# A change to a kernel

A Trainium2 kernel in raw Bass. Each change is traced through the code before it is run; then its result is given, and at the end why.

## The inputs

From the reference program:

~~~python
kernel_name = 'mk_adaln_d2_jaxref_r8_f9ac0c'
~~~

The reference program's inputs, by name, type and shape:

~~~text
L0_attn_J: float32 [4, 1024, 128]
L0_attn_W_Q: float32 [128, 128]
L0_attn_W_K: float32 [128, 128]
L0_attn_gamma: float32 [128]
L0_attn_beta: float32 [128]
L0_ffn_gate_w: float32 [8, 128]
L0_ffn_gate_b: float32 [8]
L0_ffn_w1: float32 [8, 128, 512]
L0_ffn_b1: float32 [8, 512]
L0_ffn_w2: float32 [8, 512, 128]
L0_ffn_b2: float32 [8, 128]
L0_c: float32 [4, 128]
L0_wmod: float32 [128, 768]
L1_attn_W_emb: float32 [2048, 128]
L1_attn_W_anchor: float32 [64, 64]
L1_attn_W_out: float32 [128, 1024]
L1_attn_b_out: float32 [128]
L1_ffn_w1_w: float32 [512, 128]
L1_ffn_w1_s: float32 [512]
L1_ffn_w2_w: float32 [512, 128]
L1_ffn_w2_s: float32 [512]
L1_ffn_h1_w: float32 [512, 512]
L1_ffn_h1_s: float32 [512]
L1_ffn_h2_w: float32 [512, 512]
L1_ffn_h2_s: float32 [512]
L1_ffn_w3_w: float32 [128, 512]
L1_ffn_w3_s: float32 [128]
L1_c: float32 [4, 128]
L1_wmod: float32 [128, 768]
~~~

## The kernel

This version passes the check below. Parts that the changes do not touch are left out, as marked.

~~~python
import itertools
from contextlib import ExitStack
import concourse.bass as bass
from concourse import mybir
ALU = mybir.AluOpType
ACT = mybir.ActivationFunctionType
F32 = mybir.dt.float32
F32R = mybir.dt.float32r
I32 = mybir.dt.int32
U32 = mybir.dt.uint32
X = mybir.AxisListType.X
B, N, D = 4, 1024, 128
T = N // 128
G, GT = 2, 4
GW = GT * 128
E, HC = 8, 4
# ... lines 17 to 22 left out
NT = (B * N * TOP_K + E * (GW - 1)) // GW
DUMMY = E * REGION
NCOL = 9
C1A0, SA0, C1B0, SB0, GA1, GABO, C1B1, SB1, GBS3 = range(NCOL)
NROW = 5
R_GG, R_GBETA, R_GB0, R_C1A1, R_SA1 = range(NROW)
# ... lines 29 to 33 left out
    def __init__(self, sem, jobs, by=1):
        self.sem, self.jobs, self.by = sem, list(jobs), by
        self.at = {job: i for i, job in enumerate(self.jobs)}
# ... lines 37 to 43 left out
    def raise_(self, job):
        assert self.jobs[self.raised % len(self.jobs)] == job, (job, self.jobs[self.raised % len(self.jobs)])
        self.raised += 1
        return self.sem, self.by
class Once:
    def __init__(self, sem, jobs):
        self.sem, self.jobs = sem, list(jobs)
        self.at = {job: i for i, job in enumerate(self.jobs)}
        self.raised = 0
    def done(self, job):
        return self.sem, self.at[job] + 1
    def raise_(self, job):
        assert self.jobs[self.raised] == job, (job, self.jobs[self.raised])
        self.raised += 1
        return self.sem, 1
def build(nc, ins, out):
    ctx = ExitStack()
    with ctx:
        def sb(name, shape, dt=F32):
            return ctx.enter_context(nc.sbuf_tensor(name, shape, dt))
        def sem(name):
            return ctx.enter_context(nc.semaphore(name))
        def f(ap):
            return ap.bitcast(F32)
        xa = sb("xa", [128, B, T, 128])
# ... lines 69 to 74 left out
        onehot = sb("onehot", [32, 1024], F32R)
        rows = sb("rows", [128, B, NROW, 128])
        modt = sb("modt", [128, B, NCOL])
        ident = sb("ident", [128, 128])
        wwt = sb("wwt", [128, 128])
        ltri = sb("ltri", [128, 128], F32R)
        ones_r = sb("ones_r", [128, 128], F32R)
# ... lines 82 to 86 left out
        fs = sb("fs", [128, 4 * HC + 1])
        neghalf = sb("neghalf", [128, T])
        jv = sb("jv", [128, 32])
# ... lines 90 to 102 left out
        pad = sb("pad", [128, 1])
# ... lines 104 to 107 left out
        bout = sb("bout", [128, 1])
        stats = sb("stats", [128, T, 6])
        LNS = ("L0a", "L0i", "L0b", "L1a", "L1b")
        mv = {k: sb(f"mv_{k}", [128, T, 2]) for k in LNS}
        ve = {k: sb(f"ve_{k}", [128, T]) for k in LNS}
        rs = {k: sb(f"rs_{k}", [128, B, T]) for k in LNS}
        nmr = {k: sb(f"nmr_{k}", [128, B, T]) for k in ("L0a", "L0b")}
        silu = sb("silu", [128, 8])
        gs = sb("gs", [128, 128])
        pmean = sb("pmean", [128, 1])
# ... lines 118 to 138 left out
        def at(name, kb, shape, dt=F32):
            return nc.alloc_sbuf_tensor_at(name, shape, dt, offset=arena_at + kb * 1024)
# ... lines 141 to 146 left out
        raw = [at(f"raw{i}", 24 * i, [128, 2, 2, 512]) for i in range(2)]
# ... lines 148 to 152 left out
        oh_f = at("oh_f", 48, [32, 1024])
# ... lines 154 to 159 left out
        pm = at("pm", 76, [128, 2, 128])
        pcat = at("pcat", 77, [128, 2, 128])
        zb = at("zb", 80, [128, 2, T, 128])
        h1T = at("h1T", 88, [128, 2, G, GW])
        h1 = at("h1", 96, [128, 2, T, 128])
        wm = at("wm", 80, [128, 2, 768])
        mod = at("mod", 88, [128, 2, 6, 128])
        all_rows = at("all_rows", 96, [128, NROW, 128])
# ... lines 168 to 173 stand in the diff
        yT = at("yT", 90, [128, 2, GW])
        ended = at("ended", 72, [128, NT, E])
        ended_at = at("ended_at", 79, [128, NT, E])
        mpick = at("mpick", 73, [128, NT, HC, E])
# ... lines 178 to 188 left out
        ps = ctx.enter_context(nc.psum_tensor("ps", [128, 8, 512], F32))
        scratch = nc.dram_tensor("rows_by_batch", (B, NROW * 128), F32, kind="Internal").ap()
# ... lines 191 to 193 left out
        gs2, ts, cs, bs, tiles_ = range(G), range(T), range(HC), range(B), range(NT)
        bgs = [(b, g) for b in bs for g in gs2]
        l_mod, l_mod1, l_ln, l_small, l_rows, l_rows1, l_scr, l_ffn, l_emb, l_dummy, l_pad = (sem(n) for n in
            ("mod_loaded", "mod1_loaded", "gamma_beta_loaded", "small_loaded", "rows_loaded", "rows1_loaded", "rows_written",
             "ffn_loaded", "emb_loaded", "dummy_written", "pads_written"))
        l_x = [sem(f"x_loaded{b}") for b in bs]
        l_w = [sem(f"w_loaded{q}") for q in range(4)]
# ... lines 201 to 208 stand in the diff
        pe_zT, pe_h0 = Once(sem("pe_zT"), bgs), Once(sem("pe_h0"), bgs)
        pe_gram, pe_P = Once(sem("pe_gram"), bs), Once(sem("pe_P"), bs)
# ... lines 211 to 223 stand in the diff
        dve_gt, dve_gap, dve_sel, dve_w = (Once(sem(n), bs) for n in ("dve_gt", "dve_gap", "dve_sel", "dve_w"))
        dve_rank, dve_pos = Once(sem("dve_rank"), bs), Once(sem("dve_pos"), bs)
        dve_tot, dve_meta, dve_ypos = Once(sem("dve_tot"), bs), sem("dve_meta"), sem("dve_ypos")
# ... lines 227 to 230 left out
        mp_x, mp_f, mp_s, mp_y = (Once(sem(n), o) for n, o in
                                  (("mp_x", tiles_), ("mp_f", jcs), ("mp_s", tiles_), ("mp_y", tiles_)))
        ma_hi, ma_gelu, ma_y = (Once(sem(n), o) for n, o in (("ma_hi", tiles_), ("ma_gelu", jcs), ("ma_y", tiles_)))
        md_lo, md_split, md_y = (Once(sem(n), o) for n, o in (("md_lo", tiles_), ("md_split", jcs), ("md_y", tiles_)))
# ... lines 235 to 240 left out
        pe_logits = Events(sem("pe_logits"), ts)
        pe_maxT = Events(sem("pe_maxT"), ts)
        pe_shift = Events(sem("pe_shift"), ts)
        pe_z = Events(sem("pe_z"), ts)
        pe_attnT = Events(sem("pe_attnT"), [(t, h) for t in ts for h in range(2)])
# ... lines 246 to 255 left out
        act_maxT = Events(sem("act_maxT"), ts)
        act_exp = Events(sem("act_exp"), ts)
        act_attnT = Events(sem("act_attnT"), [(t, h) for t in ts for h in range(2)])
# ... lines 259 to 274 left out
        dve_max = Events(sem("dve_max"), ts)
        dve_rec = Events(sem("dve_rec"), ts)
# ... lines 277 to 286 left out
        every = [v for i, v in enumerate(every) if v not in every[:i] and v not in ln_events] + ln_events
# ... lines 288 to 290 left out
                    (1, "h2"): (pe_ffn, (1, "h1", 3))}
        ffn_outs = [j for o in ffn_order for j in ffn_jobs(*o)]
# ... lines 293 to 298 stand in the diff
        L1_PARTS = [(fab, 0, 1024), (fh1, 1024, 2048), (fh2, 3072, 2048), (fy, 5120, 512)]
        def hset(s):
            return hid[:, s] if s < 2 else hidc[:, 0]
        def col(j, b):
            return modt[:, b, j:j + 1]
        def over_tiles(row, b, n):
            return rows[:, b, row, :].unsqueeze(1).broadcast_to([128, n, 128])
# ... lines 306 to 309 left out
        def _(sp):
            def load(dst, src, s):
                sp.dma_start(dst, src).then_inc(s, 16)
            for ev in every:
                sp.sem_inc(ev.sem, ev.credit())
# ... lines 315 to 320 left out
            for dst, src in [(wkq[:, 0, :], ins["W_K"]), (wkq[:, 1, :], ins["W_Q"]), (gatew[:, :], ins["gate_w"]),
                             (bout[:, :], ins["b_out"]), (fs[:, :], ins["scales"]), (b1[:, :], ins["b1"]),
                             (b2[:, :], ins["b2"]), (gateb[:, :], ins["gate_b"].partition_broadcast(128))]:
                load(dst, src, l_small)
            for b in range(1, B):
                load(xa[:, b], by_tile(ins["x"][b]), l_x[b])
            def expert_weights(q):
# ... lines 328 to 339 stand in the diff
            for q in range(4):
                sp.wait_ge(w_lo[q], 2)
                load(wsplit[2 * q:2 * q + 2].rearrange("e p n -> p e n"),
# ... lines 343 to 345 left out
            sp.wait_ge(w_stored[2], 16)
            load(ffn_raw[:, :], ins["ffn"], l_ffn)
            sp.wait_ge(dve_meta, 1)
            sp.nop(nofuse=True)
            row = sp.alloc_register("row")
# ... lines 351 to 354 left out
            def weights(j):
                sp.reg_load(which, expert[0:1, j:j + 1])
                load(f(wbuf[:, j % 3]).rearrange("p w s n -> p (w s n)"),
                     wsplit[bass.ds(sp.snap(which), 1)].rearrange("o p n -> p (o n)"), m_w[j % 3])
# ... lines 359 to 361 left out
            def store_y(j):
                sp.wait_ge(*md_y.done(j))
                load(ydisp[j * GW:(j + 1) * GW, :].rearrange("(p i) d -> p i d", i=GT), ysb[:, j % 2], y_stored[j % 2])
            for q in range(4):
                sp.wait_ge(w_stored[q], 16)
            sp.wait_ge(dve_ypos, 1)
            for j in range(3):
                weights(j)
            sp.wait_ge(l_dummy, 16)
            sp.wait_ge(l_pad, E * 16)
            for b in bs:
                sp.wait_ge(scattered[b], TOP_K * T * 16)
# ... lines 374 to 378 left out
            for j in tiles_:
                if j >= 2:
                    store_y(j - 2)
                if j + 3 < NT:
                    sp.wait_ge(*mp_x.done(j))
                    tile_rows(j + 3)
                    sp.wait_ge(*mp_s.done(j))
# ... lines 386 to 388 left out
            for b in bs:
                for g in gs2:
                    sp.wait_ge(*dve_res.now(("F", g), b))
                    load(by_tile(out[b])[:, g * GT:(g + 1) * GT, :], xb[:, b % 2, g * GT:(g + 1) * GT, :],
                         out_stored[b % 2][g])
            for i in range(2):
                for g in gs2:
                    sp.wait_ge(out_stored[i][g], 16 * B // 2)
        @block.gpsimd
        def _(pool):
            gp = nc.gpsimd
            gp.memset(ident[:, :], 0.0).then_inc(u_pool, 1)
            gp.memset(ones[:, :], 1.0).then_inc(u_pool, 1)
            gp.memset(ones_f[:, :], 1.0).then_inc(u_pool, 1)
            gp.memset(neghalf[:, :], -0.5).then_inc(u_pool, 1)
            gp.memset(oh_f[:, :], 0.0).then_inc(u_pool, 1)
# ... lines 405 to 414 left out
            gp.memset(zeros[:, :, :], 0.0).then_inc(u_pool, 1)
            def rstd(k, b):
                pool.wait_ge(*dve_var[k].done(b))
                gp.tensor_tensor(rs[k][:, b, :], ve[k][:, :], neghalf[:, :], ALU.pow)\
                    .then_inc(*pool_rs[k].raise_(b))
            def scatter(b, part):
                pool.wait_ge(*act_h1.done((b, 1)))
                pool.wait_ge(*dve_pos.done(b))
                for t in part:
# ... lines 424 to 436 stand in the diff
                    if b and (t, k) == (g * GT, 0):
                        pool.wait_ge(*dve_comb.now(g, b - 1))
                    gp.indirect_dma_start(yb[:, k, t, :], None, ydisp,
# ... lines 440 to 445 left out
            def modulate(g, b):
                pool.wait_ge(*norm["L1a"].now(g, b))
                h = hn[:, g * GT:(g + 1) * GT, :]
                gp.tensor_tensor(h, h, over_tiles(R_C1A1, b, GT), ALU.mult).then_inc(*pool_mul.raise_(g))
                pool.wait_ge(*pool_mul.now(g, b))
                gp.tensor_tensor(h, h, over_tiles(R_SA1, b, GT), ALU.add).then_inc(*pool_h.raise_(g))
# ... lines 452 to 459 left out
            for b in bs:
                more = b + 1 < B
# ... lines 462 to 469 left out
                for t in range(1, T):
# ... lines 471 to 475 left out
                    gp.tensor_tensor(asum, asum, ring[:, 2 * (t % 2):2 * (t % 2) + 2, :]
                                     .rearrange("p a n -> p (a n)"), ALU.add).then_inc(*pool_asum.raise_(t))
# ... lines 478 to 486 left out
                if more:
                    pool.wait_ge(*dve_split.now((1, "ab", HC - 1), b))
# ... lines 489 to 491 left out
        def _(act):
            sc = nc.scalar
            def copy(dst, src, scale=1.0):
                return sc.activation(dst, src, ACT.Copy, scale=scale)
# ... lines 496 to 499 left out
            def from_psum(bank, dst, ev, job, func=ACT.Copy, **kw):
                sc.activation(dst, ps[:, bank, :], func, **kw).then_inc(*ev.raise_(job))
            def expert_hi(q):
                act.wait_ge(l_w[q], 32)
                if q >= 2:
                    act.wait_ge(w_stored[q - 2], 16)
                copy(parts[q % 2][:, :, :, :, :].rearrange("p e w s n -> p w e s n")[:, :, :, 0, :], raw[q % 2][:, :, :, :])\
# ... lines 507 to 513 stand in the diff
                        last.then_inc(*ev.raise_((b, t // GT)))
            def z_made(b):
                if b >= 2:
                    act.wait_ge(*pe_zT.done((b - 2, 1)))
                normalize("L0a", xa[:, b], z[:, b % 2], b, act_z)
# ... lines 519 to 522 left out
            def h0T_out(b, g):
                act.wait_ge(*pe_zT.done((b, g)))
                if b >= 2:
                    act.wait_ge(*pe_jn.done((b - 2, 1)))
                from_psum(z_bank(b, g), h0T[:, b % 2, g, :], act_h0T, (b, g), ACT.Identity, scale=col(C1A0, b), bias=col(SA0, b))
            def h0_out(b, g):
                act.wait_ge(*pe_h0.done((b, g)))
                if b:
                    act.wait_ge(*pe_gram.done(b - 1))
                from_psum(z_bank(b, g), h0[:, g * GT:(g + 1) * GT, :].rearrange("p t d -> p (t d)"), act_h0, (b, g))
            def gram_out(b):
                act.wait_ge(*pe_gram.done(b))
                if b:
                    act.wait_ge(*pe_P.done(b - 1))
                copy(gs[:, :], ps[:, 1, 0:128]).then_inc(*act_gs.raise_(b))
            def h1T_out(b, g):
                act.wait_ge(*pe_zbT.done((b, g)))
                if b >= 2:
                    act.wait_ge(*pe_gate.done(b - 2))
                    act.wait_ge(*pe_h1.done((b - 2, 1)))
                from_psum(7, h1T[:, b % 2, g, :], act_h1T, (b, g), ACT.Identity, scale=col(C1B0, b), bias=col(SB0, b))
            def h1_out(b, g):
                act.wait_ge(*pe_h1.done((b, g)))
                if b >= 2:
                    act.wait_ge(scattered[b - 2], TOP_K * T * 16)
                from_psum(7, h1[:, b % 2, g * GT:(g + 1) * GT, :].rearrange("p t d -> p (t d)"), act_h1, (b, g))
            def tanh(b):
                act.wait_ge(*dve_gap.done(b))
# ... lines 551 to 556 stand in the diff
            load_table(ACT.Tanh)
            def first_half(b):
                for g in gs2:
# ... lines 560 to 593 stand in the diff
            def x_hi(j):
                act.wait_ge(*mp_x.done(j))
                if j >= 2:
                    act.wait_ge(*mp_f.done((j - 2, HC - 1)))
# ... lines 598 to 643 left out
            def hidden(g, part, b, midway=None):
                dst = hset(sets[g, part])
# ... lines 646 to 699 left out
            for b in bs:
                more = b + 1 < B
# ... lines 702 to 757 left out
        def _(dve):
            v = nc.vector
            flat = "p a n -> p (a n)"
            first, second = [sem("dve_chain_a"), 0], [sem("dve_chain_b"), 0]
            chains = {"setup": first, "rows": first, "experts": first, **{b: second for b in bs}}
            def settle(own, ins_):
                chain = chains[own]
                chain[1] += 1
                ins_.then_inc(chain[0], 1)
                dve.wait_ge(chain[0], chain[1])
# ... lines 768 to 779 left out
            def split(own, dst_hi, dst_lo, src, ev, job):
                settle(own, v.tensor_copy(dst_hi, src))
                v.tensor_tensor(dst_lo, src, f(dst_hi), ALU.subtract).then_inc(*ev.raise_(job))
# ... lines 783 to 786 left out
            def over_j(ap, n=E):
                return ap.unsqueeze(1).broadcast_to([128, NT, n])
            def inverse_root(k, b):
                own, y, v_ = "rows", rs[k][:, b, :], ve[k][:, :]
                dve.wait_ge(*dve_var[k].done(b))
                settle(own, v.tensor_scalar(y.bitcast(I32), v_.bitcast(I32), -0.5, ROOT_BITS, ALU.mult, ALU.add))
                for _ in range(3):
# ... lines 794 to 802 stand in the diff
            def minus_mean(k, b):
                if b < POOL_ROOTS[k]:
                    dve.wait_ge(*pool_rs[k].done(b))
                v.scalar_tensor_tensor(nmr[k][:, b, :], mv[k][:, :, 0], -1.0, rs[k][:, b, :], ALU.mult, ALU.mult)\
                    .then_inc(*dve_nmr[k].raise_(b))
            def centred(b):
                own = "rows"
                dve.wait_ge(*pe_P.done(b))
                if b >= 2:
                    dve.wait_ge(*pe_jn.done((b - 2, 1)))
                v.scalar_tensor_tensor(pm[:, b % 2, :], ps[:, 1, 128:256], D ** -0.5, ident[:, :], ALU.mult, ALU.add)\
                    .then_inc(*dve_pm.raise_(b))
# ... lines 815 to 823 stand in the diff
            def inner_stats(b):
                for g in gs2:
# ... lines 826 to 832 stand in the diff
                        last = v.scalar_tensor_tensor(xa[:, b, t, :], jn(t, 4), rs["L0i"][:, b, t:t + 1], xa[:, b, t, :],
                                                      ALU.mult, ALU.add)
                    last.then_inc(*dve_x1.raise_((b, g)))
                dve.wait_ge(*dve_x1.done((b, 1)))
            def second_stats(b):
                v.memset(pad[:, :], 0.0)
                norm_stats("rows", "L0b", 0, [xa[:, b, t, :] for t in ts]).then_inc(*dve_var["L0b"].raise_(b))
            def choose(b):
                own = "rows"
                dve.wait_ge(*pe_gate.done(b))
                v.tensor_tensor(gt[:, :, :], ps[:, 6, GATES].rearrange("p (t e) -> p t e", t=T), over_t(gateb[:, :]),
                                ALU.add).then_inc(*dve_gt.raise_(b))
                dve.wait_ge(*dve_gt.done(b))
                settle(own, v.tensor_reduce(best[:, 0, :], gt[:, :, :], X, ALU.max))
                for k, src in enumerate((gt, g2)):
# ... lines 848 to 851 left out
                    if k == 0:
# ... lines 853 to 856 left out
                        v.tensor_tensor(gap[:, :], best[:, 0, :], best[:, 2, :], ALU.subtract).then_inc(*dve_gap.raise_(b))
                v.tensor_tensor(sel[:, :, :], chosen[:, b, 0], chosen[:, b, 1], ALU.add).then_inc(*dve_sel.raise_(b))
                dve.wait_ge(*dve_sel.done(b))
            def totals(b):
                settle("rows", v.tensor_reduce(tsum[:, :], f(sel[:, :, :]).rearrange("p t e -> p e t"), X, ALU.add))
                dve.wait_ge(*pe_rank.done(b))
                v.tensor_tensor(tot[:, :], f(tot[:, :]), tsum[:, :], ALU.add).then_inc(*dve_tot.raise_(b))
            def weights(b):
                dve.wait_ge(*act_th.done(b))
                v.tensor_scalar(wgt[:, b, 0, :], th[:, :], 0.5, 0.5, ALU.mult, ALU.add)
                v.tensor_scalar(wgt[:, b, 1, :], th[:, :], -0.5, 0.5, ALU.mult, ALU.add).then_inc(*dve_w.raise_(b))
            def positions(b):
                own = "rows"
                dve.wait_ge(*pe_rank.done(b))
                v.tensor_tensor(rank[:, :, :], ps[:, 6, RANKS].rearrange("p (t e) -> p t e", t=T), over_t(erow[:, :]),
                                ALU.add).then_inc(*dve_rank.raise_(b))
                dve.wait_ge(*dve_rank.done(b))
                settle(own, v.tensor_tensor(place[:, :, :, :], chosen[:, b],
                                            rank[:, :, :].unsqueeze(1).broadcast_to([128, TOP_K, T, E]), ALU.mult))
                settle(own, v.tensor_reduce(posf[:, b], place[:, :, :, :], X, ALU.add))
                v.tensor_copy(pos[:, b], posf[:, b]).then_inc(*dve_pos.raise_(b))
            def plan_tiles():
# ... lines 879 to 909 left out
                v.tensor_reduce(b2sel[:, :], ended_at[:, :, :], X, ALU.add).then_inc(dve_meta, 1)
            def y_positions():
# ... lines 912 to 918 left out
                settle(own, v.tensor_tensor(movedf[:, :], movedf[:, :], posf[:, :, :, :].rearrange("p b k t -> p (b k t)"),
                                            ALU.add))
                v.tensor_copy(ypos[:, :, :, :].rearrange("p b k t -> p (b k t)"), movedf[:, :]).then_inc(dve_ypos, 1)
            def remainders(q, i):
                dve.wait_ge(*w_hi.done(q))
# ... lines 924 to 969 stand in the diff
            v.tensor_scalar(tot[:, :], jv[:, 0:E], 0.0, None, ALU.mult)
# ... lines 971 to 1014 stand in the diff
                w, at_, n = L1_PARTS[i]
                dve.wait_ge(*f_hi.done(i))
                v.tensor_tensor(w[:, 1, :], ffn_raw[:, at_:at_ + n], f(w[:, 0, :]), ALU.subtract).then_inc(f_lo, 1)
# ... lines 1018 to 1021 left out
            def split_expert(j, c):
# ... lines 1023 to 1026 left out
                if c in ACT_HI:
                    v.tensor_tensor(lo, ring[:, c, :], f(hi), ALU.subtract).then_inc(*md_split.raise_((j, c)))
# ... lines 1029 to 1062 left out
            def normalized(k, g, b):
                dve.wait_ge(*root[k].now(g, b))
                for i in range(GT):
                    t = g * GT + i
                    dst = hn[:, t, :] if k == "L1a" else misc[:, g, i * 128:(i + 1) * 128]
# ... lines 1068 to 1112 left out
            def hidden(g, part, b, midway=None):
                if (g, part) in set_free:
                    ev, job = set_free[g, part]
                    dve.wait_ge(*ev.now(job, b))
                dst = hset(sets[g, part])
# ... lines 1118 to 1154 left out
            settle("rows", v.tensor_reduce(flag[:, :], ps[0:1, 0, 0:128], X, ALU.max))
            settle("rows", v.tensor_scalar(flag[:, :], flag[:, :], 0.0, None, ALU.is_gt))
# ... lines 1157 to 1165 left out
            for b in bs:
                more = b + 1 < B
# ... lines 1168 to 1225 left out
        def _(pe):
            te = nc.tensor
# ... lines 1228 to 1231 left out
            def three(out_, w, x, first, last_, all_=True):
                te.matmul(out_, w(0), x(0), start=first, stop=False)
                if not all_:
                    return te.matmul(out_, w(0), x(1), start=False, stop=last_)
                te.matmul(out_, w(0), x(1), start=False, stop=False)
                return te.matmul(out_, w(1), x(0), start=False, stop=last_)
            def tiles(x, g):
                return [x[:, t, :] for t in range(g * GT, (g + 1) * GT)]
# ... lines 1240 to 1246 stand in the diff
                    pe.wait_ge(*act_h0.done((b - 1, g if b < 2 else 1)))
                transposes(z_bank(b, g), tiles(z[:, b % 2], g)).then_inc(*pe_zT.raise_((b, g)))
            def h0_back(b, g):
                pe.wait_ge(*act_h0T.done((b, g if b < 2 else 1)))
                if g and b >= 2:
                    pe.wait_ge(*act_h0.done((b, 0)))
                transposes(z_bank(b, g), quarters(h0T[:, b % 2, g, :])).then_inc(*pe_h0.raise_((b, g)))
            def gram(b):
                if b:
                    pe.wait_ge(*dve_pm.done(b - 1))
                for g in gs2:
                    pe.wait_ge(*act_h0.done((b, g)))
                    for t in range(g * GT, (g + 1) * GT):
                        last = te.matmul(ps[:, 1, 0:128], h0[:, t, :], h0[:, t, :], start=t == 0, stop=t == T - 1)
                last.then_inc(*pe_gram.raise_(b))
            def product(b):
                pe.wait_ge(*act_gs.done(b))
                te.matmul(ps[:, 1, 128:256], wwt[:, :], gs[:, :], start=True, stop=True).then_inc(*pe_P.raise_(b))
            def first_half(b):
                for g in gs2:
                    z_transposed(b, g)
                for g in gs2:
                    h0_back(b, g)
                gram(b)
                product(b)
# ... lines 1272 to 1276 left out
            def jn_raw(b):
                pe.wait_ge(*dve_pm.done(b))
                if b:
                    pe.wait_ge(*dve_var["L0i"].done(b - 1))
                for g in gs2:
                    rows_times(b, 2, pm[:, b % 2, :], g, pe_raw)
            def jn_centred(b):
                pe.wait_ge(*dve_pcat.done(b))
                for g in gs2:
                    if b:
# ... lines 1287 to 1293 stand in the diff
                    pe.wait_ge(*act_h0.done((1, 1)))
                transposes(7, tiles(zb[:, b % 2], g)).then_inc(*pe_zbT.raise_((b, g)))
            def h1_back(b, g):
# ... lines 1297 to 1307 left out
            def ranks(b):
# ... lines 1309 to 1311 left out
                r_ = ps[:, 6, RANKS]
                last = te.matmul(r_, ltri[:, :], sel[:, :, :].rearrange("p t e -> p (t e)"), start=True, stop=False)
                for t in range(T - 1):
                    n = T - 1 - t
                    last = te.matmul(r_[:, (t + 1) * E:], ones_r[:, :],
                                     sel[:, t, :].unsqueeze(1).broadcast_to([128, n, E]),
                                     start=False, stop=False, skip_group_check=True)
                last = te.matmul(r_, ones_r[:, :], tot[:, :].unsqueeze(1).broadcast_to([128, T, E]),
# ... lines 1320 to 1364 stand in the diff
            pe.wait_ge(*dve_tot.done(B - 1))
            pe.wait_ge(*dve_rank.done(B - 1))
            te.matmul(ps[:, 6, COUNTS], ones_r[:, :], tot[:, :], start=True, stop=True).then_inc(pe_cnt, 1)
# ... lines 1368 to 1472 left out
            def first_layer(g, b, all_):
                pe.wait_ge(*dve_hT.now(("ffn", g), b))
                for c in cs:
                    for k in "ab":
                        pe.wait_ge(*bank_read((g, k, c), b))
                        at_ = ("ab".index(k) * HC + c) * 128
                        three(ps[:, ffn_bank(g, k, c), :], lambda i: fab[:, i, at_:at_ + 128], lambda i: hT[:, i, g, :],
                              True, True, all_).then_inc(*pe_ffn.raise_((g, k, c)))
            def hidden_layer(g, part, w, src, b, all_, midway=None):
                x = hset(sets[g, src])
                for pair in range(2):
                    if pair and midway:
                        midway()
                    for kc in cs:
                        pe.wait_ge(*dve_split.now((g, src, kc), b))
                        for o in (2 * pair, 2 * pair + 1):
                            if kc == 0:
                                pe.wait_ge(*bank_read((g, part, o), b))
                            at_ = kc * 512 + o * 128
# ... lines 1492 to 1544 left out
            def second_layer(all_):
# ... lines 1546 to 1551 left out
                for b in bs:
                    more = b + 1 < B
# ... lines 1554 to 1636 left out
~~~

## The check

Each version is built for the chip and then run in the instruction-level simulator with its race detector on. The run must end, and the outputs must be finite and agree with the reference within bounds. A version can fail by a data race, a semaphore race, a deadlock, NaN or inf, wrong values, a read of memory that it has not written, or a refusal by the build. The simulator fills memory that was never written with NaN and refuses most reads of bytes that still belong to an earlier tile.

## Change 1, to the kernel above

~~~diff
--- before.py
+++ after.py
@@ -168,6 +168,7 @@
         work = at("work", 99, [128, 4, 128])
         gb_rows = at("gb_rows", 101, [128, 2, 128])
         wkq = at("wkq", 102, [128, 2, 128])
+        first_rows = at("first_rows", 103, [128, 2, 128])
         wbuf = at("wbuf", 56, [128, 3, 2, 2, 512], F32R)
         xs = at("xs", 80, [128, 3, GT, 128])
         ysb = at("ysb", 86, [128, 2, GT, 128])
@@ -201,8 +202,9 @@
         w_stored = [sem(f"w_stored{q}") for q in range(4)]
         scattered = [sem(f"scattered{b}") for b in bs]
         u_pool, u_silu = sem("consts_made"), sem("silu_made")
-        pe_setup = Once(sem("pe_setup"), ["raw0", "raw1", "ww", "cols", "iota"])
-        dve_setup = Once(sem("dve_setup"), ["mod", "rows", "modt", "wwt", "consts", "jv"])
+        pe_setup = Once(sem("pe_setup"), ["cols0", "raw0", "raw1", "ww", "rows", "cols"])
+        dve_setup = Once(sem("dve_setup"), ["modt0", "wwt", "consts", "rows", "modt", "jv"])
+        act_raw, pool_rows, pool_mod = Once(sem("act_raw"), range(2)), Once(sem("pool_rows"), range(2)), sem("pool_mod")
         w_hi, w_lo = Once(sem("w_hi"), range(4)), [sem(f"w_lo{q}") for q in range(4)]
         f_hi, f_lo = Once(sem("f_hi"), range(4)), sem("f_lo")
         u_emb, u_anch, u_anch_hi, u_vout = (sem(n) for n in ("emb_made", "anch_made", "anch_hi", "vout_made"))
@@ -211,13 +213,14 @@
         pe_raw, pe_jn = Once(sem("pe_raw"), bgs), Once(sem("pe_jn"), bgs)
         pe_zbT, pe_h1 = Once(sem("pe_zbT"), bgs), Once(sem("pe_h1"), bgs)
         pe_gate, pe_rank, pe_cnt = Once(sem("pe_gate"), bs), Once(sem("pe_rank"), bs), sem("pe_cnt")
-        act_z, act_zb = Once(sem("act_z"), bgs), Once(sem("act_zb"), bgs)
+        act_z, act_zb = Once(sem("act_z"), bgs[1:]), Once(sem("act_zb"), bgs[1:])
+        dve_z = Once(sem("dve_z"), ["z", "zb"])
         act_h0T, act_h0 = Once(sem("act_h0T"), bgs), Once(sem("act_h0"), bgs)
         act_h1T, act_h1 = Once(sem("act_h1T"), bgs), Once(sem("act_h1"), bgs)
         act_gs, act_th = Once(sem("act_gs"), bs), Once(sem("act_th"), bs)
         dve_var = {k: Once(sem(f"dve_var_{k}"), bs) for k in ("L0a", "L0i", "L0b")}
         dve_nmr = {k: Once(sem(f"dve_nmr_{k}"), bs) for k in ("L0a", "L0b")}
-        POOL_ROOTS = {"L0a": B, "L0i": B, "L0b": 1}
+        POOL_ROOTS = {"L0a": 3, "L0i": 2, "L0b": 1}
         pool_rs = {k: Once(sem(f"pool_rs_{k}"), range(n)) for k, n in POOL_ROOTS.items()}
         dve_pm, dve_pcat = Once(sem("dve_pm"), bs), Once(sem("dve_pcat"), bs)
         dve_x1 = Once(sem("dve_x1"), bgs)
@@ -293,6 +296,10 @@
         FFN_BANKS = 6
         def ffn_bank(*job):
             return 2 + (ffn_outs.index(job) + 1) % FFN_BANKS
+        def z_done(b, g):
+            return act_z.done((b, g)) if b or g else dve_z.done("z")
+        def zb_done(b, g):
+            return act_zb.done((b, g)) if b or g else dve_z.done("zb")
         def z_bank(b, g):
             return 7 if g and b < 2 else 0
         GATES, RANKS, COUNTS = slice(0, T * E), slice(T * E, 2 * T * E), slice(2 * T * E, 2 * T * E + E)
@@ -328,12 +335,13 @@
                 for i, w in enumerate(("w1", "w2")):
                     load(raw[q % 2][:, i].rearrange("p e n -> p (e n)"), ins[w][:, q * 1024:(q + 1) * 1024], l_w[q])
             expert_weights(0)
-            sp.wait_ge(*dve_setup.done("rows"))
-            load(scratch.rearrange("b (r d) -> b r d", r=NROW), all_rows[0:B], l_scr)
-            sp.wait_ge(l_scr, 16)
-            for first, s in ((True, l_rows), (False, l_rows1)):
-                r = slice(0, R_GB0) if first else slice(R_GB0, NROW)
-                load(rows[:, :, r, :], scratch.rearrange("b (r d) -> b r d", r=NROW)[:, r, :].partition_broadcast(128), s)
+            for i, s in enumerate((l_rows, l_rows1)):
+                r = (slice(0, R_GB0), slice(R_GB0, NROW))[i]
+                there = scratch.rearrange("b (r d) -> b r d", r=NROW)[:, r, :]
+                sp.wait_ge(*pool_rows.done(i))
+                load(there, all_rows[0:B, r], l_scr)
+                sp.wait_ge(l_scr, 16 * (i + 1))
+                load(rows[:, :, r, :], there.partition_broadcast(128), s)
             expert_weights(1)
             sp.wait_ge(u_pool, 10)
             load(disp[DUMMY:DUMMY + GW, :].rearrange("(p i) d -> p i d", i=GT), zeros[:, :, :], l_dummy)
@@ -424,13 +432,37 @@
                     for k in range(TOP_K):
                         gp.indirect_dma_start(disp, bass.IndirectOffsetOnAxis(pos[:, b, k, t:t + 1].bitcast(U32), 0),
                                               h1[:, b % 2, t, :], None).then_inc(scattered[b], 16)
-            for k, b in (("L0a", 0), ("L0a", 1), ("L0a", 2), ("L0i", 0), ("L0a", 3), ("L0b", 0), ("L0i", 1)):
+            done = [0]
+            def settled(ins_):
+                done[0] += 1
+                ins_.then_inc(pool_mod, 1)
+                pool.wait_ge(pool_mod, done[0])
+            def modulation(l):
+                pool.wait_ge(*act_raw.done(l))
+                mj = mod[0:B, l].rearrange("p (a j) d -> p j a d", a=2)
+                w_ = work[0:B]
+                settled(gp.tensor_scalar(mj[:, 1], mj[:, 1], 1.0, None, ALU.add))
+                settled(gp.tensor_scalar(w_[:, 0:2, :], mj[:, 2], 0.0, 2.0, ALU.is_ge, ALU.mult))
+                settled(gp.tensor_scalar(w_[:, 0:2, :], w_[:, 0:2, :], -1.0, None, ALU.add))
+                settled(gp.tensor_tensor(w_[:, 2:4, :], w_[:, 0:2, :], mj[:, 2], ALU.mult))
+                settled(gp.tensor_scalar(w_[:, 2:4, :], w_[:, 2:4, :], 0.25, None, ALU.max))
+                settled(gp.tensor_tensor(mj[:, 2], w_[:, 0:2, :], w_[:, 2:4, :], ALU.mult))
+            r_ = all_rows[0:B]
+            rstd("L0a", 0)
+            modulation(0)
+            pool.wait_ge(l_ln, 32)
+            settled(gp.tensor_tensor(r_[:, R_GG, :], mod[0:B, 0, 2, :], gb_rows[0:B, 0, :], ALU.mult))
+            gp.tensor_tensor(r_[:, R_GBETA, :], mod[0:B, 0, 2, :], gb_rows[0:B, 1, :], ALU.mult)\
+                .then_inc(*pool_rows.raise_(0))
+            rstd("L0a", 1)
+            modulation(1)
+            settled(gp.tensor_copy(r_[:, R_GB0, :], mod[0:B, 0, 5, :]))
+            settled(gp.tensor_copy(r_[:, R_C1A1, :], mod[0:B, 1, 1, :]))
+            gp.tensor_copy(r_[:, R_SA1, :], mod[0:B, 1, 0, :]).then_inc(*pool_rows.raise_(1))
+            for k, b in (("L0i", 0), ("L0b", 0), ("L0i", 1), ("L0a", 2)):
                 rstd(k, b)
             for b in bs:
-                scatter(b, range(0, 4))
-                if b + 2 < B:
-                    rstd("L0i", b + 2)
-                scatter(b, range(4, T))
+                scatter(b, ts)
             def gather(b, places):
                 for t, k in places:
                     g = t // GT
@@ -507,7 +539,7 @@
                     .then_inc(*w_hi.raise_(q))
             def normalize(k, src, dst, b, ev):
                 act.wait_ge(*dve_nmr[k].done(b))
-                for t in ts:
+                for t in ts if b else range(GT, T):
                     last = sc.activation(dst[:, t, :], src[:, t, :], ACT.Identity, scale=rs[k][:, b, t:t + 1],
                                          bias=nmr[k][:, b, t:t + 1])
                     if t % GT == GT - 1:
@@ -551,6 +583,11 @@
                 if b:
                     act.wait_ge(*dve_w.done(b - 1))
                 sc.activation(th[:, :], gap[:, :], ACT.Tanh, scale=0.5).then_inc(*act_th.raise_(b))
+            def raw_out(l):
+                act.wait_ge(*pe_setup.done(f"raw{l}"))
+                for j in range(2):
+                    last = copy(mod[0:B, l, 3 * j:3 * j + 3, :].rearrange("p j d -> p (j d)"), ps[0:B, 2 + 2 * l + j, 0:384])
+                last.then_inc(*act_raw.raise_(l))
             act.wait_ge(l_mod, 32)
             sc.activation(silu[:, :], silu[:, :], ACT.Silu).then_inc(u_silu, 1)
             act.wait_ge(u_pool, 5)
@@ -560,34 +597,28 @@
                     h0T_out(b, g)
                 for g in gs2:
                     h0_out(b, g)
+                gram_out(b)
+            raw_out(0)
             z_made(0)
+            raw_out(1)
+            act.wait_ge(*dve_setup.done("modt0"))
+            first_half(0)
+            z_made(1)
+            first_half(1)
             act.wait_ge(*dve_setup.done("modt"))
-            first_half(0)
-            gram_out(0)
-            z_made(1)
-            z_made(2)
-            first_half(1)
-            gram_out(1)
             for b in bs:
-                more = b + 2 < B
                 zb_made(b)
                 for g in gs2:
                     h1T_out(b, g)
-                    if more:
-                        h0T_out(b + 2, g)
-                if b + 1 < B:
-                    expert_hi((0, 1, 3)[b])
+                if b + 2 < B:
+                    z_made(b + 2)
                 for g in gs2:
                     h1_out(b, g)
-                    if more:
-                        h0_out(b + 2, g)
-                if more:
-                    gram_out(b + 2)
-                if b == 0:
-                    z_made(3)
                 tanh(b)
-                if b == 1:
-                    expert_hi(2)
+                if b + 2 < B:
+                    first_half(b + 2)
+                for q in ((0,), (1,), (2, 3), ())[b]:
+                    expert_hi(q)
             act.wait_ge(l_ffn, 16)
             for i, (w, at_, n) in enumerate(L1_PARTS):
                 copy(w[:, 0, :], ffn_raw[:, at_:at_ + n]).then_inc(*f_hi.raise_(i))
@@ -794,9 +825,21 @@
                     settle(own, v.tensor_tensor(newton[:, 0, :], y, v_, ALU.mult))
                     settle(own, v.scalar_tensor_tensor(newton[:, 1, :], newton[:, 0, :], -0.5, y, ALU.mult, ALU.mult))
                     settle(own, v.scalar_tensor_tensor(y, newton[:, 1, :], 1.5, y, ALU.add, ALU.mult))
+            def norm_ready(k, b):
+                if b >= POOL_ROOTS[k]:
+                    inverse_root(k, b)
+                minus_mean(k, b)
+            def half_normalized(k, dst, job):
+                for t in range(GT):
+                    last = v.tensor_scalar(dst[:, 0, t, :], xa[:, 0, t, :], mv[k][:, t, 0:1], rs[k][:, 0, t:t + 1],
+                                           ALU.subtract, ALU.mult)
+                last.then_inc(*dve_z.raise_(job))
             def beta(b):
                 dve.wait_ge(*act_z.done((b, 1)))
-                settle("rows", v.tensor_tensor(xa[:, b], xa[:, b], over_tiles(R_GBETA, b, T), ALU.add))
+                if b == 0:
+                    dve.wait_ge(*dve_z.done("z"))
+                row = over_tiles(R_GBETA, b, T) if b else first_rows[:, 1, :].unsqueeze(1).broadcast_to([128, T, 128])
+                settle("rows", v.tensor_tensor(xa[:, b], xa[:, b], row, ALU.add))
             def first_stats(b):
                 dve.wait_ge(l_x[b], 16)
                 norm_stats("rows", "L0a", 0, [xa[:, b, t, :] for t in ts]).then_inc(*dve_var["L0a"].raise_(b))
@@ -815,9 +858,10 @@
                 dve.wait_ge(*dve_pm.done(b))
                 settle(own, v.tensor_reduce(pmean[:, :], pm[:, b % 2, :], X, ALU.add))
                 settle(own, v.tensor_scalar(pmean[:, :], pmean[:, :], -1.0 / D, None, ALU.mult))
-                if b == 0:
+                if b == 1:
                     dve.wait_ge(l_rows, 16)
-                v.scalar_tensor_tensor(pcat[:, b % 2, :], pm[:, b % 2, :], pmean[:, :], rows[:, b, R_GG, :], ALU.add, ALU.mult)\
+                v.scalar_tensor_tensor(pcat[:, b % 2, :], pm[:, b % 2, :], pmean[:, :],
+                                       rows[:, b, R_GG, :] if b else first_rows[:, 0, :], ALU.add, ALU.mult)\
                     .then_inc(*dve_pcat.raise_(b))
             def jn(t, bank):
                 return ps[:, bank + t // GT, (t % GT) * 128:(t % GT + 1) * 128]
@@ -826,7 +870,8 @@
                     dve.wait_ge(*pe_raw.done((b, g)))
                 norm_stats("rows", "L0i", 0, [jn(t, 2) for t in ts]).then_inc(*dve_var["L0i"].raise_(b))
             def residual_1(b):
-                dve.wait_ge(*pool_rs["L0i"].done(b))
+                if b < POOL_ROOTS["L0i"]:
+                    dve.wait_ge(*pool_rs["L0i"].done(b))
                 for g in gs2:
                     dve.wait_ge(*pe_jn.done((b, g)))
                     for t in range(g * GT, (g + 1) * GT):
@@ -924,46 +969,36 @@
                 v.tensor_tensor(parts[q % 2][:, :, i, 1, :], raw[q % 2][:, i], f(parts[q % 2][:, :, i, 0, :]),
                                 ALU.subtract).then_inc(w_lo[q], 1)
             first_stats(0)
-            minus_mean("L0a", 0)
-            def modulation(l):
-                m = mod[0:B, l]
-                for j in range(2):
-                    last = v.tensor_copy(m[:, 3 * j:3 * j + 3, :].rearrange("p j d -> p (j d)"), ps[0:B, 2 * l + j, 0:384])
-                settle("setup", last)
-                mj = m.rearrange("p (a j) d -> p j a d", a=2)
-                w_ = work[0:B]
-                v.tensor_scalar(mj[:, 1], mj[:, 1], 1.0, None, ALU.add)
-                v.tensor_scalar(w_[:, 0:2, :], mj[:, 2], 0.0, 2.0, ALU.is_ge, ALU.mult)
-                settle("setup", v.scalar_tensor_tensor(w_[:, 2:4, :], mj[:, 2], -1.0, mj[:, 2], ALU.mult, ALU.max))
-                settle("setup", v.tensor_scalar(w_[:, 2:4, :], w_[:, 2:4, :], 0.25, None, ALU.max))
-                settle("setup", v.scalar_tensor_tensor(mj[:, 2], w_[:, 0:2, :], -1.0, w_[:, 2:4, :], ALU.add, ALU.mult))
-            dve.wait_ge(*pe_setup.done("raw0"))
-            modulation(0)
-            dve.wait_ge(*pe_setup.done("raw1"))
-            modulation(1)
-            dve.wait_ge(l_ln, 32)
-            v.memset(pad[:, :], 0.0).then_inc(*dve_setup.raise_("mod"))
-            r_ = all_rows[0:B]
-            v.tensor_tensor(r_[:, R_GG, :], mod[0:B, 0, 2, :], gb_rows[0:B, 0, :], ALU.mult)
-            v.tensor_tensor(r_[:, R_GBETA, :], mod[0:B, 0, 2, :], gb_rows[0:B, 1, :], ALU.mult)
-            v.tensor_copy(r_[:, R_GB0, :], mod[0:B, 0, 5, :])
-            v.tensor_copy(r_[:, R_C1A1, :], mod[0:B, 1, 1, :])
-            v.tensor_copy(r_[:, R_SA1, :], mod[0:B, 1, 0, :]).then_inc(*dve_setup.raise_("rows"))
-            dve.wait_ge(l_small, 8 * 16)
-            dve.wait_ge(*pe_setup.done("cols"))
-            pt = ps[:, 1, 0:8 * B].rearrange("p (j b) -> p b j", b=B)
-            v.tensor_copy(modt[:, :, C1A0:GA1 + 1], pt[:, :, 0:5])
-            v.tensor_scalar(modt[:, :, GABO], pt[:, :, 4], bout[:, :], None, ALU.mult)
-            v.tensor_copy(modt[:, :, C1B1:SB1 + 1], pt[:, :, 5:7])
-            v.tensor_scalar(modt[:, :, GBS3], pt[:, :, 7], fs[:, 4 * HC:4 * HC + 1], None, ALU.mult).then_inc(*dve_setup.raise_("modt"))
+            dve.wait_ge(*pe_setup.done("cols0"))
+            pt = ps[:, 1, 0:2 * B].rearrange("p (j b) -> p b j", b=B)
+            v.tensor_scalar(modt[:, :, C1A0], pt[:, :, 0], 1.0, None, ALU.add)
+            v.tensor_copy(modt[:, :, SA0], pt[:, :, 1]).then_inc(*dve_setup.raise_("modt0"))
+            norm_ready("L0a", 0)
+            half_normalized("L0a", z, "z")
             dve.wait_ge(*pe_setup.done("ww"))
-            v.tensor_copy(wwt[:, :], ps[:, 4, 0:128]).then_inc(*dve_setup.raise_("wwt"))
+            v.tensor_copy(wwt[:, :], ps[:, 6, 0:128]).then_inc(*dve_setup.raise_("wwt"))
             dve.wait_ge(u_pool, 9)
             v.tensor_copy(ltri[:, :], tri_f[:, :])
             v.tensor_copy(ones_r[:, :], ones_f[:, :]).then_inc(*dve_setup.raise_("consts"))
-            v.tensor_copy(onehot[:, :], oh_f[:, :])
-            dve.wait_ge(*pe_setup.done("iota"))
-            settle("setup", v.tensor_copy(jv[:, :], ps[:, 5, 0:32]))
+            first_stats(1)
+            dve.wait_ge(*pe_setup.done("rows"))
+            v.tensor_copy(first_rows[:, :, :].rearrange("p r d -> p (r d)"), ps[:, 6, 0:256])\
+                .then_inc(*dve_setup.raise_("rows"))
+            dve.wait_ge(*dve_setup.done("rows"))
+            centred(0)
+            norm_ready("L0a", 1)
+            beta(0)
+            inner_stats(0)
+            dve.wait_ge(l_small, 8 * 16)
+            dve.wait_ge(*pe_setup.done("cols"))
+            pt = ps[:, 6, 0:6 * B].rearrange("p (j b) -> p b j", b=B)
+            v.tensor_copy(modt[:, :, C1B0:GA1 + 1], pt[:, :, 0:3])
+            v.tensor_scalar(modt[:, :, GABO], pt[:, :, 2], bout[:, :], None, ALU.mult)
+            v.tensor_copy(modt[:, :, C1B1:SB1 + 1], pt[:, :, 3:5])
+            v.tensor_scalar(modt[:, :, GBS3], pt[:, :, 5], fs[:, 4 * HC:4 * HC + 1], None, ALU.mult).then_inc(*dve_setup.raise_("modt"))
+            settle("setup", v.tensor_copy(jv[:, :], ps[:, 6, 128:160]))
+            residual_1(0)
+            second_stats(0)
             v.tensor_scalar(order[:, :], jv[:, 0:E], -1.0, float(E), ALU.mult, ALU.add)
             v.tensor_scalar(erow[:, :], jv[:, 0:E], float(REGION), None, ALU.mult)
             v.tensor_scalar(thr[:, :], jv[:, 0:E], float(GW), None, ALU.mult)
@@ -971,44 +1006,38 @@
             v.tensor_tensor(upto[:, :, :], jv[:, 0:E].unsqueeze(1).broadcast_to([128, E, E]),
                             jv[:, 0:E].unsqueeze(2).broadcast_to([128, E, E]), ALU.is_le).then_inc(*dve_setup.raise_("jv"))
             dve.wait_ge(*dve_setup.done("jv"))
+            norm_ready("L0b", 0)
+            half_normalized("L0b", zb, "zb")
+            centred(1)
+            beta(1)
+            inner_stats(1)
+            v.tensor_copy(onehot[:, :], oh_f[:, :])
+            first_stats(2)
             def both(q):
                 for i in range(2):
                     remainders(q, i)
-            first_stats(1)
-            minus_mean("L0a", 1)
-            centred(0)
-            first_stats(2)
-            beta(0)
-            inner_stats(0)
-            minus_mean("L0a", 2)
-            first_stats(3)
-            residual_1(0)
-            second_stats(0)
-            minus_mean("L0a", 3)
-            centred(1)
-            minus_mean("L0b", 0)
-            beta(1)
-            inner_stats(1)
             for b in bs:
+                choose(b)
+                if b == 0:
+                    norm_ready("L0a", 2)
                 if b + 1 < B:
                     residual_1(b + 1)
-                choose(b)
+                positions(b)
                 if b + 1 < B:
                     second_stats(b + 1)
-                    inverse_root("L0b", b + 1)
-                    minus_mean("L0b", b + 1)
-                positions(b)
+                    norm_ready("L0b", b + 1)
+                totals(b)
+                weights(b)
+                if b == 0:
+                    first_stats(3)
+                    norm_ready("L0a", 3)
+                for q in ((0,), (1,), (2, 3), ())[b]:
+                    both(q)
                 if b + 2 < B:
                     centred(b + 2)
-                if b + 1 < B:
-                    both((0, 1, 3)[b])
-                if b + 2 < B:
                     beta(b + 2)
                     inner_stats(b + 2)
-                totals(b)
-                weights(b)
-                if b == 1:
-                    both(2)
+                    inverse_root("L0i", b + 2)
             plan_tiles()
             y_positions()
             for i in range(4):
@@ -1240,7 +1269,7 @@
             def quarters(x):
                 return [x[:, t * 128:(t + 1) * 128] for t in range(GT)]
             def z_transposed(b, g):
-                pe.wait_ge(*act_z.done((b, g)))
+                pe.wait_ge(*z_done(b, g))
                 if g and b >= 2:
                     pe.wait_ge(*act_h0T.done((b, 0)))
                 elif b:
@@ -1287,7 +1316,7 @@
                         pe.wait_ge(*dve_x1.done((b - 1, g)))
                     rows_times(b, 4, pcat[:, b % 2, :], g, pe_jn)
             def zb_transposed(b, g):
-                pe.wait_ge(*act_zb.done((b, g)))
+                pe.wait_ge(*zb_done(b, g))
                 if g or b:
                     pe.wait_ge(*(act_h1T.done((b, 0)) if g else act_h1.done((b - 1, 1))))
                 else:
@@ -1320,45 +1349,61 @@
                                  start=False, stop=True)
                 last.then_inc(*pe_rank.raise_(b))
             pe.wait_ge(u_silu, 1)
+            for j, at_ in enumerate((1, 0)):
+                last = te.matmul(ps[:, 1, j * B:(j + 1) * B], wm[:, 0, at_ * 128:(at_ + 1) * 128], silu[:, 0:4],
+                                 start=True, stop=True)
+            last.then_inc(*pe_setup.raise_("cols0"))
             for l in range(2):
                 if l:
                     pe.wait_ge(l_mod1, 16)
                 for j in range(2):
-                    last = te.matmul(ps[0:B, 2 * l + j, 0:384], silu[:, 4 * l:4 * l + 4],
+                    last = te.matmul(ps[0:B, 2 + 2 * l + j, 0:384], silu[:, 4 * l:4 * l + 4],
                                      wm[:, l, 384 * j:384 * (j + 1)], start=True, stop=True)
                 last.then_inc(*pe_setup.raise_(f"raw{l}"))
             pe.wait_ge(l_small, 8 * 16)
-            te.matmul(ps[:, 4, 0:128], wkq[:, 0, :], wkq[:, 1, :], start=True, stop=True).then_inc(*pe_setup.raise_("ww"))
+            te.matmul(ps[:, 6, 0:128], wkq[:, 0, :], wkq[:, 1, :], start=True, stop=True).then_inc(*pe_setup.raise_("ww"))
             pe.wait_ge(u_pool, 7)
-            pe.wait_ge(*dve_setup.done("mod"))
-            for j, (l, at_) in enumerate([(0, 1), (0, 0), (0, 4), (0, 3), (1, 2), (1, 4), (1, 3), (1, 5)]):
-                last = te.transpose(ps[:, 1, j * B:(j + 1) * B], mod[0:B, l, at_, :], ident[0:B, 0:B])
-            last.then_inc(*pe_setup.raise_("cols"))
-            pe.wait_ge(*dve_setup.done("consts"))
-            te.matmul(ps[:, 5, 0:128], ones_r[:, :], ltri[:, :], start=True, stop=True).then_inc(*pe_setup.raise_("iota"))
+            for g in gs2:
+                z_transposed(0, g)
+            for g in gs2:
+                h0_back(0, g)
+            pe.wait_ge(*pool_rows.done(0))
             pe.wait_ge(*dve_setup.done("wwt"))
-            pe.wait_ge(*dve_setup.done("modt"))
-            first_half(0)
+            te.matmul(ps[:, 6, 0:256], ident[0:B, 0:1].broadcast_to([B, 128]),
+                      all_rows[0:B, 0:2, :].rearrange("p r d -> p (r d)"), start=True, stop=True)\
+                .then_inc(*pe_setup.raise_("rows"))
+            gram(0)
+            product(0)
             jn_raw(0)
             jn_centred(0)
-            first_half(1)
+            for g in gs2:
+                z_transposed(1, g)
+            pe.wait_ge(*pool_rows.done(1))
+            pe.wait_ge(*dve_setup.done("rows"))
+            for j, (l, at_) in enumerate([(0, 4), (0, 3), (1, 2), (1, 4), (1, 3), (1, 5)]):
+                te.transpose(ps[:, 6, j * B:(j + 1) * B], mod[0:B, l, at_, :], ident[0:B, 0:B])
+            pe.wait_ge(*dve_setup.done("consts"))
+            te.matmul(ps[:, 6, 128:256], ones_r[:, :], ltri[:, :], start=True, stop=True).then_inc(*pe_setup.raise_("cols"))
+            for g in gs2:
+                h0_back(1, g)
+            gram(1)
+            product(1)
             jn_raw(1)
             jn_centred(1)
             pe.wait_ge(*dve_setup.done("jv"))
             for b in bs:
                 for g in gs2:
                     zb_transposed(b, g)
-                    if b + 2 < B:
-                        z_transposed(b + 2, g)
                 gates(b)
                 for g in gs2:
                     h1_back(b, g)
-                    if b + 2 < B:
-                        h0_back(b + 2, g)
-                if b + 2 < B:
-                    gram(b + 2)
                 ranks(b)
                 if b + 2 < B:
+                    for g in gs2:
+                        z_transposed(b + 2, g)
+                    for g in gs2:
+                        h0_back(b + 2, g)
+                    gram(b + 2)
                     product(b + 2)
                     jn_raw(b + 2)
                     jn_centred(b + 2)
~~~

### Trace

1. Hunks in order.
- New `first_rows` at KB 103 (1 KB).
- `pe_setup` and `dve_setup` get new job lists. New semaphores are `act_raw`, `pool_rows` and `pool_mod`.
- `act_z` and `act_zb` lose job (0,0), `dve_z` is added, and `POOL_ROOTS` shrinks.
- `z_done` and `zb_done` are helpers.
- SP stores `all_rows` to `scratch` in two parts.
- Pool takes over modulation and the rows, and `rstd` is reordered.
- `normalize` for b = 0 covers t = 4..7 only. `raw_out` copies PSUM banks 2..5 to `mod`. ACT order changes.
- DVE gains `norm_ready` and `half_normalized`. `beta(0)` and `centred(0)` use `first_rows`. Setup and main loop are reordered.
- PE gains "cols0" (bank 1), uses banks 2..5 for raw, and bank 6 for ww, rows, cols and iota. Its loop is reordered.

2. Arena bytes per partition: `wkq` [2,128] fp32 is 102..103, `first_rows` 103..104, `h1` [2,8,128] 96..104, `all_rows` 5 rows 96..98.5, `work` 99..101, `gb_rows` 101..102. `mod` 88..94 lies under `h1T` 88..96, and `wm` 80..86 under `zb` 80..88. No growth past 104. Every setup buffer therefore has a later overwriter that must wait.

3. Job lists. PE raises cols0, raw0, raw1, ww, rows, cols; DVE raises modt0, wwt, consts, rows, modt, jv. Both match their lists, so the `raise_` assertions hold. `normalize` with b = 0 raises only at t = 7, job (0,1), which is the first of `bgs[1:]`.

4. Columns. C1A0 is now `wm` part 1 plus 1.0 and SA0 is part 0, with no clamp needed on either. The six transposes (0,4),(0,3),(1,2),(1,4),(1,3),(1,5) feed C1B0, SB0, GA1 (pt 0..2), GABO (pt 2), C1B1 and SB1 (pt 3,4), GBS3 (pt 5). These agree with the removed eight, shifted by two.

5. Pool arithmetic. `is_ge` then 2.0, then minus 1 gives ±1; times the gate gives |gate|; max 0.25; times the sign. The removed code computed the same value. Each step is `settled`, so each waits for the one before. Operands are SBUF only: `raw_out` on ACT does the PSUM read, as GpSimd cannot touch PSUM.

6. PSUM. Is bank 6 read while rewritten? "ww" is read by DVE, and PE waits `dve_setup.done("wwt")` before the rows matmul. PE waits "rows" before the transposes, and DVE waits "cols" before reading. `gates(0)` follows the "jv" wait. Closed. Bank 1: `gram(0)` waits `act_h0`, and ACT waited "modt0" before it. Banks 2..5: `jn_raw(0)` waits `dve_pm`, behind `pe_P(0)`, behind `act_gs(0)`, issued by ACT after both `raw_out`s on a FIFO queue. Bank 0 and bank 7 now hold only z work in this phase.
The rows matmul's stationary is `ident[0:B, 0:1].broadcast_to([B, 128])`: ones on partition 0 only, so each output row is `all_rows` row of batch 0. That is right for b = 0.

7. Statistics buffers. `ve["L0a"]` is rewritten by `first_stats(1)` after `norm_ready("L0a", 0)`, whose `minus_mean` waits `pool_rs`. `first_stats(2)` follows `norm_ready("L0a", 1)`; `first_stats(3)` follows `norm_ready("L0a", 2)`. `ve["L0i"]`: `inner_stats(1)` follows `residual_1(0)`, which waits `pool_rs`. For b = 2, 3 DVE runs `inverse_root`, settled, before `residual_1`. Pool makes L0a 0..2, L0i 0..1 and L0b 0, matching `POOL_ROOTS`.

8. Deadlock walk.
- Start: DVE reaches `norm_ready("L0a",0)` (pool's first act), ACT `raw_out(0)`, `z_made(0)`, `raw_out(1)`. Pool modulation(0) needs only `act_raw` 1. PE runs zT, h0, then waits `pool_rows` 1.
- `rstd("L0a",1)` waits `first_stats(1)`, which DVE issues before its "rows" wait. PE's "cols" waits `pool_rows` 2, needing `act_raw` 2. No cycle.
- Loop b = 0: ACT `z_made(2)` waits nmr L0a(2), which DVE makes after `choose(0)`; `pe_gate(0)` needs only the preceding `h1T_out`. `tanh(0)` precedes `first_half(2)`, and PE does `ranks(0)` before `z_transposed(2,g)`.
- b = 1: z_made(3) uses nmr L0a(3), made in trip 0.
- b = 2, 3: no `first_half`; `expert_hi(2)` and `expert_hi(3)` wait `w_stored[0]` and `w_stored[1]`, fed by trips 0 and 1. It flows.

9. Overwriters of setup buffers. `zb` over `wm`: DVE writes after "cols", hence after raw1. `h1T` over `mod`: ACT waits "modt", behind "cols", behind `pool_rows` 2. `h1[:, 1]` over `first_rows` and `wkq`: behind DVE's `beta(0)`. All closed.

10. `h1[:, 0]` over `all_rows`. Readers are PE's rows matmul (closed by "rows") and two SP DMAs. The second is `load(there, all_rows[0:B, r], l_scr)` with r = 2..4, KB 97..98.5 on partitions 0..3. Its completion is `l_scr` = 32, waited by SP alone; afterwards SP issues the `l_rows1` load.
`h1_out(0, 0)` writes `h1[:, 0, 0:4, :]`, KB 96..98, and `h1_out(0, 1)` 98..100. Does anything carry l_scr 32 to ACT?

11. Before the change there was one store, `sp.wait_ge(l_scr, 16)`, then the `l_rows` load; DVE waited `l_rows` in `centred(0)`, so the whole store was behind every later product. Now `l_rows` (moved to `centred(1)`) comes from i = 0 only, issued before SP even waits `pool_rows.done(1)`. It proves store 0, not store 1.
`h1_out(0,g)` waits only `pe_h1`, plus `scattered` for b >= 2. Back from `pe_h1`: `act_h1T`, `pe_zbT`, `dve_z` "zb" and `act_zb`, `dve_nmr` L0b, `pool_rs`, then x1, jn, P, gram. SP events on that chain are `l_x`, `l_small`, `l_mod`, `l_ln` and `l_rows`, all issued before store 1. "cols" depends on `pool_rows` 2, which starts store 1 but does not finish it. `l_w[1]`, issued after store 1, is waited by `expert_hi(1)` in trip 1, after `h1_out(0,g)`. The printed lines show no `l_rows1` wait before then; parts of `h1_back`, `gates` and `zb_made` are left out, but they belong to code that had no need of one.

12. So the DMA read of `all_rows[0:4, 2:5]` and the ACT write of `h1[0:4, 0]` are unordered. In time the store probably finishes long before, so values would come out right; only a detector that goes by ordering sees it.

13. Weighing: arithmetic, job lists, banks and slot flow agree. The surviving fault is the split store whose second completion reaches nobody but SP before ACT reuses the bytes. It holds on every schedule as a missing edge. The forecast is a data race on the `all_rows` / `h1` bytes, with a left-out wait as the main way to a pass.

Verdict before the run: it fails with a data race (chance of passing: 32 in 100).

### Result

The version failed with a data race.

~~~text
RaceCondition: Single-core race (core 0)
WRITE(h1_74) without proper synchronization with prior op READ(all_rows_77) that updates rows_written to 32, but this WRITE only waited on rows_written >= 16. The prior op is SDMA packets on HWDGE queue of SP (qSPDynamicHW) engines 0,1,2,3 (#21 on engine 0).
Prior Instruction I-167 :  SP DMACopy wait:S[pool_rows]>=2 out=[dt.float32@rows_by_batch_set+256:[[640, 4], [1, 384]]] in=[dt.float32@all_rows_77_set+256:[[640, 4], [1, 384]]] queue=qSPDynamicHW mode=Copy oob_is_err=True cce_op=AluOpType.bypass single_packet=False ant_dge_precooked=True  update:S[rows_written]+=16
Current Instruction I-1441 : ACT Activation wait:S[pe_h1]>=1 out=[dt.float32@h1_74_set:[[2048, 128], [1, 512]]] in=[dt.float32@ps_set+3584:[[4096, 128], [1, 512]], 0, 1, 0] func=ActivationFunctionType.Copy  update:S[act_h1]++1
~~~

## Trying a fix

Steps 10 to 12 found this. I-167, on `qSPDynamicHW`, is SP's second store, which reads `all_rows` and takes `rows_written` to 32. I-1441 is `h1_out(0, 0)`: its only direct wait is `pe_h1` >= 1, and the chain behind it reaches `rows_written` only at 16.

~~~diff
--- before.py
+++ after.py
@@ -576,4 +576,6 @@
             def h1_out(b, g):
                 act.wait_ge(*pe_h1.done((b, g)))
+                if (b, g) == (0, 0):
+                    act.wait_ge(l_scr, 32)
                 if b >= 2:
                     act.wait_ge(scattered[b - 2], TOP_K * T * 16)
~~~

A count of 32 needs both stores complete, and ACT issues its later `h1` writes in order behind the wait. Store 1 needs only `pool_rows` 2, which rests on `raw_out(1)`, earlier on ACT, so no cycle forms. No buffer or increment is added. The main risk is a second missing edge, likely in left-out setup buffers or `rows` readers, that the first stop hid; a pass is still the likelier end. Chance of passing: 77 in 100.

The patched version passed the check.

The pass confirms that the wait for 32 on ACT closes the reported edge and that no second fault stops the simulator's check; it was not run on a chip. The patch cures the fault and keeps the split store, but `h1_out(0, 0)` can no longer overlap store 1. "Store 1 needs only `pool_rows` 2" is false: SP first also waits for `pool_rows` 1 and `l_scr` 16. Neither rests on `h1_out(0, 0)`, so still no cycle forms.

## Why change 1 failed

The rule comes from the race detector's message, and the Trainium skill, in DMA: Bandwidth & Descriptors, agrees: only the full completion count shows that a DMA is done. Before the change one store carried all five rows, and SP waited for its 16 before the `l_rows` load that `centred(0)` needed. A chip has no other ordering here, so a late read would send `h1` values to the scratch rows.

The trace in hindsight. The forecast was right. Steps 10 and 11 decided it: they follow `l_scr` = 32 and find that it reaches SP alone, while `l_rows` proves only store 0.

One slip: step 11 says "SP events on that chain are `l_x`, `l_small`, `l_mod`, `l_ln` and `l_rows`", but PE's `pe.wait_ge(l_mod1, 16)` is on the chain too; it does not change the finding.

Step 11 left `h1_back`, `gates` and `zb_made` open as left-out lines; the failing run settles that none carries `l_scr` 32. Step 12's "probably finishes long before" is a guess about timing, which no run tested. The passes in steps 2 to 9 are consistent with the patched version passing.

To carry over. When one DMA out of a reused buffer is split in two, check that every later overwriter is ordered after the completion of each part that reads the bytes it overwrites, because a wait that proved the whole transfer may now prove only the first part.
